# A change to a kernel

A Trainium2 kernel in raw Bass. Each change is traced through the code before it is run; then its result is given, and at the end why.

## The inputs

From the reference program:

~~~python
kernel_name = 'mk_vit_tower_d1_tok_img256_r4_03af98'
~~~

The reference program's inputs, by name, type and shape:

~~~text
x: float32 [4, 1, 1024, 64]
L0_tok_d_gamma_batched: float32 [1024, 1024]
L0_tok_Wq: float32 [64, 64]
L0_tok_bq: float32 [64]
L0_tok_Wk: float32 [64, 64]
L0_tok_bk: float32 [64]
L0_tok_Wv: float32 [64, 64]
L0_tok_bv: float32 [64]
L0_tok_Wo: float32 [64, 64]
L0_tok_bo: float32 [64]
L0_tok_prelu_a: float32 []
L0_attn_qkv_w: float32 [64, 192]
L0_attn_qkv_b: float32 [192]
L0_attn_proj_w: float32 [64, 64]
L0_attn_proj_b: float32 [64]
L0_attn_rpb_table: float32 [127, 8]
L0_ffn_gamma: float32 [64]
L0_ffn_beta: float32 [64]
L0_ffn_Wr: float32 [64, 8]
L0_ffn_br: float32 [8]
L0_ffn_W1: float32 [8, 64, 128]
L0_ffn_b1: float32 [8, 128]
L0_ffn_W2: float32 [8, 128, 64]
L0_ffn_b2: float32 [8, 64]
~~~

## The kernel

This version passes the check below. Parts that the changes do not touch are left out, as marked.

~~~python
import math
import numpy as np
import concourse.bass as bass
from concourse import mybir
from contextlib import ExitStack
def vit_tower_kernel(nc, x_t, gamma_t, tok_pack, aug_pack, up_pack, wide_pack, b2_rows, rpb_rev, out):
    fp32 = mybir.dt.float32
    bf16 = mybir.dt.bfloat16
    ALU = mybir.AluOpType
    ACT = mybir.ActivationFunctionType
    AX = mybir.AxisListType.X
    P = 128
    D, N_ALL = x_t.shape
    T = gamma_t.shape[0]
    B = N_ALL // T
    NT = T // P
    HALF = T // 2
    NH, RPB = rpb_rev.shape
    DH = D // NH
    G = B * NH
    PARTS = 3
    E = b2_rows.shape[0] // PARTS
    HID = wide_pack.shape[0]
    TERMS = 6
    ROWS = TERMS * DH
    UPPER = P // 2
    MAXROWS = ROWS + PARTS
    RING = 4
    VC = 32
    FW = 2 * P
    CH = 512
    NCH = N_ALL // CH
    WARM = (5, 2, 2)
    EPS = 1e-5
    SCALE = float(DH) ** -0.5
    LOWEST = -3.0e38
    UNITS = B * E
    PHASES = (slice(0, 1), slice(1, B - 1), slice(B - 1, B))
    TILES = tuple(slice(p.start * NT, p.stop * NT) for p in PHASES)
    ds = bass.ds
    qk_scratch = nc.dram_tensor("qk_parts", [2, G, DH, TERMS, T], bf16).ap()
    v_scratch = nc.dram_tensor("v_padded", [G, P, NT * VC], fp32).ap()
    o_scratch = nc.dram_tensor("outputs", [G, VC, T], fp32).ap()
    r_scratch = nc.dram_tensor("inverse_sums", [G, T], fp32).ap()
    m_scratch = nc.dram_tensor("maxima", [2, P * VC], bf16).ap()
    f_scratch = nc.dram_tensor("bias_parts", [G, PARTS, FW], bf16).ap()
    out_v = out.rearrange("(n p) d -> p n d", p=P)
    ctx = ExitStack()
    with ctx:
        def sb(name, shape, dt):
            return ctx.enter_context(nc.sbuf_tensor(name, shape, dt))
        def sem(name):
            return ctx.enter_context(nc.semaphore(name))
        gamma_sb = sb("gamma_sb", [P, NT, T], fp32)
        x_rows = sb("x_rows", [P, N_ALL], fp32)
        tok_w = sb("tok_w", [P, tok_pack.shape[1]], fp32)
        A = D + 1
        wq_t, wk_t, wv_t = (tok_w[:, A * i:A * i + D] for i in range(3))
        bq_c, bk_c, bv_c = (tok_w[:, A * i + D:A * (i + 1)] for i in range(3))
        wo_s = tok_w[0:D, 3 * A:3 * A + D]
        w_fold = sb("w_fold", [P, P + 3 * D], fp32)
        wk_d, wq_d, wvo, vo_b = (w_fold[:, a:z] for a, z in ((0, P), (P, P + D), (P + D, P + 2 * D), (P + 2 * D, P + 3 * D)))
        bv_b = sb("bv_b", [D, P], fp32)
        qkv_w = sb("qkv_w", [P, 3 * D], fp32)
        qkv_b = sb("qkv_b", [1, 3 * D], fp32)
        qk_bias = sb("qk_bias", [P, 1], fp32)
        av_b = sb("av_b", [D, P], fp32)
        UPS = E * HID
        up_w = sb("up_w", [P, UPS + VC], fp32)
        wide_w = sb("wide_w", [P, wide_pack.shape[1]], fp32)
        w2_s = wide_w[:, 0:E * D].rearrange("p (e d) -> p e d", e=E)
        bo_b = wide_w[:, E * D:E * D + D]
# ... lines 73 to 86 left out
        f_p = sb("f_p", [NH, PARTS, FW], bf16)
        ident = sb("ident", [P, P], fp32)
        ident_b = sb("ident_b", [P, P], bf16)
        flip_b = sb("flip_b", [P, P], bf16)
        pick = sb("pick", [P, E, HID], bf16)
        rank = sb("rank", [P, B * NT, E], fp32)
        ones_done = sb("ones_done", [P, 1], fp32)
        zeros = sb("zeros", [P, NT], fp32)
        half_pow = sb("half_pow", [P, NT], fp32)
        qk_scale = sb("qk_scale", [P, 1], fp32)
        k_t = sb("k_t", [P, 2, T], fp32)
        q_t = sb("q_t", [P, 2, HALF], fp32)
        v_s = sb("v_s", [P, 2, NT, D], fp32)
        gated = sb("gated", [P, 2, T], fp32)
        ret_t = sb("ret_t", [P, HALF], fp32)
        y_s = sb("y_s", [P, NT, D], fp32)
        neg_s = sb("neg_s", [P, NT, D], fp32)
        h_all = sb("h_all", [P, B * NT, D], fp32)
        xc = sb("xc", [P, 2, NT, D], fp32)
        sq = sb("sq", [P, NT, D], fp32)
        hn = sb("hn", [P, 2, NT, D], fp32)
        mean = sb("mean", [P, 2, NT], fp32)
# ... lines 109 to 125 left out
        SQ = VC
# ... lines 127 to 157 left out
        ps = ctx.enter_context(nc.psum_tensor("ps", [P, 8, 512], fp32))
# ... lines 159 to 167 left out
        consts_ready = sem("consts_ready")
        ident_ready = sem("ident_ready")
        warm_ready = sem("warm_ready")
        bv_spread = sem("bv_spread")
        tables_ready = sem("tables_ready")
        pads_ready = sem("pads_ready")
        f_ready = sem("f_ready")
        b2_ready = sem("b2_ready")
        f_stored = sem("f_stored")
        folded = sem("folded")
        folded_copied = sem("folded_copied")
        k_projected = sem("k_projected")
        k_copied = sem("k_copied")
        q_projected = sem("q_projected")
        q_copied = sem("q_copied")
        v_projected = sem("v_projected")
        v_copied = sem("v_copied")
        tok_scored = sem("tok_scored")
        tok_gated = sem("tok_gated")
        tok_summed = sem("tok_summed")
        ret_copied = sem("ret_copied")
        y_turned = sem("y_turned")
        y_read = sem("y_read")
        h_ready = sem("h_ready")
        xc_ready = sem("xc_ready")
# ... lines 193 to 261 left out
        N_OPERANDS = 5
        N_MAX_ROWS = 16
        S1A, S2A, PVB = 0, 4, 7
        def key_bank(s, j):
            return S2A + (2 if j else s % 2)
        Q_TERMS = (slice(0, 3), slice(3, 6, 2), slice(4, 5))
        K_TERMS = (slice(2, 5), slice(0, 6, 5), slice(1, 2))
        def proj_bank(b):
            return 2 if b < B - 1 else 7
        def turn_bank(n):
            return 7 if n == B - 1 else 5
        def up_bank(k):
            return 0 if k % 2 else 2
        block = ctx.enter_context(nc.Block())
        @block.sync
        def _(sp):
            def load_twice(to, of, done):
                for j in range(2):
                    sp.dma_start(to[D * j:D * (j + 1), :], of).then_inc(done, 16)
            def load_x(b):
                cols = slice(T * b, T * (b + 1))
                load_twice(x_rows[:, cols], x_t[:, cols], x_loaded[b])
# ... lines 284 to 315 left out
            def load_values(g, u):
                sp.dma_start(v_ring[:, u, :, :],
                             v_scratch[ds(g, 1), :, :].rearrange("o p n -> (o p) n")).then_inc(values_loaded[u], 16)
# ... lines 319 to 328 left out
            def store_output(copied, par, g, u):
                sp.wait_ge(o_copied[u], copied)
                sp.dma_start(o_scratch[ds(g, 1), :, :].rearrange("o x (j q) -> o j x q", j=4), o_t[:, par, :]
                             ).then_inc(o_stored[par], 16)
            def load_sums(b):
                sp.dma_start(sums[:, b, :], o_scratch[NH * b:NH * (b + 1), DH, :].rearrange("h (r q) -> h r q", q=D)
                             ).then_inc(sums_loaded[b // (B - 1)], 16)
                for j in range(2):
                    sp.dma_start(ao_all[D * j:D * (j + 1), b, :],
                                 o_scratch[NH * b:NH * (b + 1), 0:DH, HALF * j:HALF * (j + 1)]
                                 ).then_inc(ao_loaded[b // (B - 1)], 16)
            def store_inverse(b):
                sp.wait_ge(sums_inverted, b + 1)
                sp.dma_start(r_scratch[NH * b:NH * (b + 1), :].rearrange("h (r q) -> (h r) q", q=D), inverse[:, b, :]
                             ).then_inc(inverse_stored[b // (B - 1)], 16)
            def load_inverse(b):
                sp.wait_ge(inverse_stored[b // (B - 1)], 16 * (1 if b == B - 1 else B - 1))
                for j in range(2):
                    of = r_scratch[NH * b:NH * (b + 1), HALF * j:HALF * (j + 1)]
                    sp.dma_start(inv_all[D * j:D * (j + 1), b, :],
                                 of.rearrange("h (o q) -> h o q", o=1).to_broadcast([NH, DH, HALF])
                                 ).then_inc(ao_loaded[b // (B - 1)], 16)
            for b in range(B):
                def store_parts(i, parts):
                    for qk, terms in enumerate((Q_TERMS, K_TERMS)):
                        to = qk_scratch[qk, NH * b:NH * (b + 1), :, terms[i], :].rearrange("h d c t -> (h d) c t")
                        sp.dma_start(to, parts[D * qk:D * qk + D, :].rearrange("r (c t) -> r c t", c=1).to_broadcast(
                            [D, to.shape[1], T])).then_inc(qk_stored[i], 16)
                sp.wait_ge(qk_h_ready, b + 1)
                store_parts(0, qk_h)
# ... lines 359 to 393 left out
                    def outputs_and_values():
                        if not (first and u == 0):
                            store_output(it + (2 if u else 1), (u - 1) % 2, it * RING + (u - 1), (u - 1) % RING)
                        if loads:
                            load_values(it * RING + (u - 1 + RING), (u - 1) % RING)
# ... lines 399 to 429 left out
        def _(pool):
            seq = [0]
            def after(ins):
                seq[0] += 1
                ins.then_inc(pool_seq, 1)
                pool.wait_ge(pool_seq, seq[0])
            gp = nc.gpsimd
            def ones_where(m, base, pattern, mult):
                return gp.affine_select(out=m, in_=m, compare_op=ALU.not_equal, fill=1.0, base=base,
                                        pattern=pattern, channel_multiplier=mult)
            after(gp.memset(ident[:, :], 0.0))
            ones_where(ident[:, :], 0, [[-1, P]], 1).then_inc(ident_ready, 1)
            for m, value in ((f_diff[:, :], 0.0), (b2_p[:, :, :, :], 0.0),
                             (k_ring[UPPER // 2:UPPER, :, :], 1.0), (k_ring[UPPER + UPPER // 2:P, :, :], 1.0)):
# ... lines 444 to 459 left out
            pool.wait_ge(wide_loaded, 16)
            pool.wait_ge(ident_ready, 1)
            gp.tensor_scalar(proj_diag[:, :], ident[0:D, 0:D], proj_b[0:D, :], None, ALU.mult).then_inc(diag_ready, 1)
            pool.wait_ge(tables_ready, 1)
            def power(n):
                par = n % 2
                pool.wait_ge(vare_ready, n + 1)
                gp.tensor_tensor(rstd[:, par, :], vare[:, par, :], half_pow[:, :], ALU.pow).then_inc(rstd_ready, 1)
            for n in range(B):
                power(n)
            def bias_residual(b):
                h_b = h_all[:, NT * b:NT * (b + 1), :]
                pool.wait_ge(bias_kept, 1)
                pool.wait_ge(xc_ready, b + 1)
                gp.tensor_tensor(h_b, h_b, proj_bb[:, :].rearrange("p (m d) -> p m d", m=1).to_broadcast([P, NT, D]),
                                 ALU.add).then_inc(h_biased, 1)
            def split_maxima(g2, v):
                g = g2 * 2 + v
# ... lines 478 to 481 left out
                def step(n, ins):
                    ins.then_inc(max_seq, 1)
                    pool.wait_ge(max_seq, k + n)
# ... lines 485 to 500 left out
            def scale_attention(b):
                pool.wait_ge(ao_loaded[b // (B - 1)], 4 * 16 * (1 if b == B - 1 else B - 1))
                gp.tensor_tensor(ao_all[:, b, :], ao_all[:, b, :], inv_all[:, b, :], ALU.mult).then_inc(ao_scaled, 1)
            def square_late(b):
                n = B + b
                pool.wait_ge(xc_ready, n + 1)
                pool.wait_ge(var_ready, n)
                gp.tensor_tensor(sq[:, :, :], xc[:, n % 2, :, :], xc[:, n % 2, :, :], ALU.mult).then_inc(sq_ready, 1)
            def exp_gap(h):
                pool.wait_ge(gap_ready, h + 1)
                gp.tensor_tensor(e_gap[:, TILES[h]], e_base[:, TILES[h]], gap[:, TILES[h]], ALU.pow
                                 ).then_inc(e_gap_ready, 1)
# ... lines 513 to 524 left out
        def _(act):
            A = nc.scalar
            def square(n):
                act.wait_ge(xc_ready, n + 1)
                act.wait_ge(var_ready, n)
                A.activation(sq[:, :, :], xc[:, n % 2, :, :], ACT.Square).then_inc(sq_ready, 1)
            def flat(a, b, rows=P):
                return ps[0:rows, a:b, :].rearrange("p a n -> p (a n)")
            def leave_k(b):
                act.wait_ge(k_projected, b + 1)
                if b >= 2:
                    act.wait_ge(tok_scored, (b - 1) * NT)
                A.activation(k_t[:, b % 2, :], flat(5, 7), ACT.Identity, bias=bk_c).then_inc(k_copied, 1)
            def leave_q(b):
                act.wait_ge(q_projected, b + 1)
                if b >= 2:
                    act.wait_ge(tok_scored, (b - 1) * NT)
                A.activation(q_t[:, b % 2, :], ps[:, 7, :], ACT.Identity, bias=bq_c).then_inc(q_copied, 1)
            def leave_ret(n):
                act.wait_ge(tok_summed, (n + 1) * NT)
                act.wait_ge(y_turned, n)
                A.activation(ret_t[:, :], ps[:, 4, :], ACT.Copy).then_inc(ret_copied, 1)
            def leave_hn(n):
                act.wait_ge(hn_turned, n + 1)
                act.wait_ge(vv_done, n)
                A.activation(hn_t[:, :], ps[:, turn_bank(n), :], ACT.Copy).then_inc(hn_t_copied, 1)
            def high_part(n):
                act.wait_ge(qk_done, n + 1)
                act.wait_ge(bias_copied, 2)
                act.wait_ge(qk_stored[0], n * 2 * 16)
                A.activation(qk_h[:, :], flat(5, 7), ACT.Identity, bias=qk_bias[:, 0:1]).then_inc(qk_h_ready, 1)
            def middle_part(n):
                act.wait_ge(qk_r_ready, n + 1)
                act.wait_ge(qk_stored[1], n * 2 * 16)
                A.activation(qk_m[:, :], qk_rest[:, :], ACT.Copy).then_inc(qk_m_ready, 1)
            def leave_vv(n):
                act.wait_ge(vv_done, n + 1)
                act.wait_ge(v_stored, n * 16)
                for j in range(2):
                    last = A.activation(
                        v_pad[:, :, NT // 2 * j:NT // 2 * (j + 1), 0:DH].rearrange("p h m c -> p m h c"),
                        ps[:, 5 + j, 0:HALF // 2].rearrange("p (m h c) -> p m h c", h=NH, c=DH), ACT.Copy)
                last.then_inc(v_pad_ready, 1)
            act.wait_ge(folded, 1)
            A.activation(w_fold[:, :], ps[:, 3, 0:P + 3 * D], ACT.Copy).then_inc(folded_copied, 1)
            leave_k(0)
            leave_q(0)
            for b in range(B):
                if b >= 1:
                    leave_ret(b - 1)
                if b >= 2:
                    leave_hn(b - 2)
                    high_part(b - 2)
                    middle_part(b - 2)
                    leave_vv(b - 2)
                if b + 1 < B:
                    leave_k(b + 1)
                    leave_q(b + 1)
                if b == 0:
                    act.wait_ge(bias_turned, 1)
                    act.wait_ge(tables_ready, 1)
                    A.activation(qk_bias[:, :], ps[:, 7, 0:1], ACT.Identity, scale=qk_scale[:, 0:1]).then_inc(bias_copied, 1)
                    A.activation(av_b[:, :], ps[0:D, 7, P:2 * P], ACT.Copy).then_inc(bias_copied, 1)
                    act.wait_ge(bias_spread, 1)
                    A.activation(proj_bb[:, :], ps[:, 7, 2 * P:2 * P + D], ACT.Copy).then_inc(bias_kept, 1)
                if b >= 1:
                    square(b - 1)
# ... lines 592 to 601 left out
            def output_copy(it, g, u):
                v = (u - 1) % RING
                act.wait_ge(pv_done[3], g * (NT // 4) + 1)
                act.wait_ge(o_stored[v % 2], it * 32 + 16 * (-1, 0, 0, 1)[u] + 1)
                A.activation(o_t[:, v % 2, :], ps[:, PVB, 0:2 * P], ACT.Copy).then_inc(o_copied[v], 1)
            def attend_act(it, first, last):
                for u in range(RING):
# ... lines 609 to 626 left out
            def gelu(k):
                act.wait_ge(up_done, k + 1)
                if k >= 2:
                    act.wait_ge(hid_scaled, k - 1)
                bank, e = up_bank(k), k % E
                A.activation(hid[:, k % 2, :], ps[:, bank:bank + 2, :].rearrange("p a n -> p (a n)"),
                             ACT.Gelu, bias=b1_s[:, e:e + 1]).then_inc(gelu_done, 1)
            def leave_ye(b):
                act.wait_ge(down_done, E * (b + 1))
                act.wait_ge(ffn_done, b)
                if b < B - 1:
                    A.activation(ye_t, ps[:, 6, :], ACT.Copy).then_inc(ye_copied, 1)
                    return
                for i in range(2):
                    cols = slice(HALF // 2 * i, HALF // 2 * (i + 1))
                    A.activation(ye_t[:, cols], ps[:, 6, cols], ACT.Copy).then_inc(ye_copied, 1)
            def norm_copy(b):
                act.wait_ge(xn_turned, b + 1)
                A.activation(xf[:, b, :], ps[:, 7, :], ACT.Identity, scale=gam_c, bias=bet_c).then_inc(xf_ready, 1)
            def logits_copy(b):
                act.wait_ge(routed, b + 1)
                act.wait_ge(lg_turned, 2)
                A.activation(lg_t[0:UPPER, 0, :], ps[0:UPPER, 7, :], ACT.Copy).then_inc(lg_t_copied, 1)
            def weights_copy(h):
                batches = PHASES[h]
                n = batches.stop - batches.start
                act.wait_ge(w_turned, h + 1)
                A.activation(wt[:, batches, :].rearrange("p b n -> p (b n)"), ps[:, 7, :].bitcast(bf16)[:, 0:n * HALF],
                             ACT.Copy).then_inc(w_t_copied, n)
            WITHIN = {E - 1: (weights_copy, 1), E + 1: (leave_ye, 0), E + 4: (norm_copy, B - 1),
                      E + 6: (logits_copy, B - 1), 2 * E + 1: (leave_ye, 1), 2 * E + 5: (weights_copy, 2),
# ... lines 658 to 668 left out
        def _(dve):
            V = nc.vector
            def chain(counter, base):
                count = [0]
                def step(ins):
                    count[0] += 1
                    ins.then_inc(counter, 1)
                    dve.wait_ge(counter, base + count[0])
                return step
            V.memset(sq[:, :, :], 0.0).then_inc(warm_ready, 1)
            dve.wait_ge(tok_w_loaded, 2 * 16)
            V.tensor_copy(bv_b[:, :], bv_c[0:D, :].to_broadcast([D, P])).then_inc(bv_spread, 1)
            V.memset(half_pow[:, :], -0.5)
            V.memset(zeros[:, :], 0.0)
            V.memset(qk_scale[0:D, :], SCALE)
            V.memset(qk_scale[D:P, :], 1.0).then_inc(tables_ready, 1)
            for e in range(E):
                V.memset(rank[:, :, e:e + 1], float(E - e))
            def small_tables():
                dve.wait_ge(aug_loaded, 3 * 16)
                V.tensor_scalar(qkv_w[:, 0:D], qkv_w[:, 0:D], SCALE, None, ALU.mult).then_inc(qk_scaled, 1)
                dve.wait_ge(small_loaded, 3 * 16)
                dve.wait_ge(pads_ready, 1)
# ... lines 692 to 704 left out
            def over_d(m):
                return m.rearrange("p (m o) -> p m o", o=1).to_broadcast([P, NT, D])
            def norm_center(src, n):
                par = n % 2
                step = chain(norm_seq, 2 * n)
                step(V.tensor_reduce(mean[:, par, :], src, AX, ALU.add))
                step(V.tensor_scalar(nmean[:, par, :], mean[:, par, :], -1.0 / D, None, ALU.mult))
                V.tensor_tensor(xc[:, par, :, :], src, over_d(nmean[:, par, :]), ALU.add).then_inc(xc_ready, 1)
            def norm_var(n):
                par = n % 2
                dve.wait_ge(sq_ready, n + 1)
                V.tensor_reduce(var[:, par, :], sq[:, :, :], AX, ALU.add).then_inc(var_ready, 1)
                dve.wait_ge(var_ready, n + 1)
                V.tensor_scalar(vare[:, par, :], var[:, par, :], 1.0 / D if n < B else (1.0 + EPS) / D,
                                EPS if n < B else EPS * EPS, ALU.mult, ALU.add).then_inc(vare_ready, 1)
            def norm_scale(n):
                par = n % 2
                dve.wait_ge(rstd_ready, n + 1)
                dve.wait_ge(xc_ready, n + 1)
                V.tensor_tensor(hn[:, par, :, :].rearrange("p (c j) d -> p j c d", j=2),
                                xc[:, par, :, :].rearrange("p (j c) d -> p j c d", j=2),
                                rstd[:, par, :].rearrange("p (j c o) -> p j c o", j=2, o=1
                                                          ).to_broadcast([P, 2, NT // 2, D]),
                                ALU.mult).then_inc(hn_ready, 1)
            def row_max(g, s, par):
                dve.wait_ge(s1_ready, g * NT + (s + 1))
                bank = S1A + 2 * (s % 2)
                V.tensor_reduce(nmax[:, par, s:s + 1], ps[:, bank:bank + 2, :].rearrange("p a n -> p (a n)"),
                                AX, ALU.max, negate=True).then_inc(s1_reduced[s % 2], 1)
            def turn_maxima(n, par, sent):
                dve.wait_ge(max_split, n + 1)
                if sent is not None:
                    for j in range(2):
                        dve.wait_ge(max_rows[sent[0]][j], sent[1])
                V.transpose(max_t[:, par, :], max_p[:, par, :]).then_inc(max_turned[par], 1)
            def gate(b, s):
                at = b * NT + s
                if b == 0 and s % 2 == 0:
                    dve.wait_ge(gamma_loaded[s // 2], 16)
                dve.wait_ge(tok_scored, at + 1)
                if at >= 2:
                    dve.wait_ge(tok_summed, at - 1)
                V.tensor_tensor(gated[:, s % 2, :], ps[:, 2 * (s % 2):2 * (s % 2) + 2, :].rearrange("p a n -> p (a n)"),
                                gamma_sb[:, s, :], ALU.mult).then_inc(tok_gated, 1)
            def leave_v(b):
                dve.wait_ge(v_projected, b + 1)
                if b == 0:
                    dve.wait_ge(folded_copied, 1)
                if b >= 2:
                    dve.wait_ge(tok_summed, (b - 1) * NT)
                V.tensor_tensor(v_s[:, b % 2, :, :].rearrange("p (j c) d -> p j c d", j=2),
                                ps[:, 5:7, 0:HALF // 2].rearrange("p j (c d) -> p j c d", d=D),
                                vo_b.rearrange("p (a c d) -> p a c d", a=1, c=1).to_broadcast([P, 2, NT // 2, D]),
                                ALU.add).then_inc(v_copied, 1)
            def activate(n):
                h_n = h_all[:, NT * n:NT * (n + 1), :]
                dve.wait_ge(y_turned, n + 1)
                if n == 0:
                    dve.wait_ge(wide_loaded, 16)
                bo_m = bo_b.rearrange("p (a b d) -> p a b d", a=1, b=1).to_broadcast([P, NT // 2, 2, D])
                V.tensor_tensor(y_s[:, :, :].rearrange("p (j c) d -> p c j d", j=2),
                                ps[:, 7, :].rearrange("p (c j d) -> p c j d", j=2, d=D), bo_m,
                                ALU.add).then_inc(y_read, 1)
                dve.wait_ge(y_read, n + 1)
                V.tensor_scalar(neg_s[:, :, :], y_s[:, :, :], 0.0, alpha, ALU.min, ALU.mult).then_inc(y_seq, 1)
                dve.wait_ge(y_seq, n + 1)
                V.scalar_tensor_tensor(out=h_n, in0=y_s[:, :, :], scalar=0.0, in1=neg_s[:, :, :],
                                       op0=ALU.max, op1=ALU.add).then_inc(h_ready, 1)
            def first_center(n):
                dve.wait_ge(h_ready, n + 1)
                norm_center(h_all[:, NT * n:NT * (n + 1), :], n)
            def rest_part(n):
                dve.wait_ge(qk_h_ready, n + 1)
                dve.wait_ge(qk_l_ready, n)
                V.scalar_tensor_tensor(out=qk_rest[:, :], in0=ps[:, 5:7, :].rearrange("p a n -> p (a n)"),
                                       scalar=qk_bias[:, 0:1], in1=qk_h[:, :], op0=ALU.add,
                                       op1=ALU.subtract).then_inc(qk_r_ready, 1)
            def low_part(n):
                dve.wait_ge(qk_r_ready, n + 1)
                dve.wait_ge(qk_m_ready, n + 1)
                dve.wait_ge(qk_stored[2], n * 2 * 16)
                V.tensor_tensor(qk_l[:, :], qk_rest[:, :], qk_m[:, :], ALU.subtract).then_inc(qk_l_ready, 1)
# ... lines 787 to 806 left out
            def first_maxima(a, z):
                for i in range(a, z):
                    row_max(i // NT, i % NT, i // NT)
# ... lines 810 to 823 left out
            def invert_sums(b):
                dve.wait_ge(sums_loaded[b // (B - 1)], 16 * (1 if b == B - 1 else B - 1))
                V.reciprocal(inverse[:, b, :], sums[:, b, :]).then_inc(sums_inverted, 1)
            def add_residual(b):
                h_b = h_all[:, NT * b:NT * (b + 1), :]
                dve.wait_ge(proj_done, b + 1)
                dve.wait_ge(h_biased, b + 1)
                V.tensor_tensor(h_b, h_b, ps[:, proj_bank(b), :].rearrange("p (m d) -> p m d", d=D),
                                ALU.add).then_inc(res_seq, 1)
            def center(b):
                dve.wait_ge(res_seq, b + 1)
                norm_center(h_all[:, NT * b:NT * (b + 1), :], B + b)
            def variance(b):
                norm_var(B + b)
            def scale(b):
                norm_scale(B + b)
            def norm_affine(b):
                dve.wait_ge(xn_turned, b + 1)
                V.tensor_scalar(xf[:, b, :], ps[:, 1, :], gam_c, bet_c, ALU.mult, ALU.add).then_inc(xf_ready, 1)
            def attend_dve(it, first, last):
                for u in range(RING):
# ... lines 845 to 861 left out
            def tiles(m, h):
                return m[:, TILES[h]]
            def tiles_e(m, h):
                return m[:, TILES[h], :]
            def over_e(m, h):
                return tiles(m, h).rearrange("p (m o) -> p m o", o=1).to_broadcast([P, TILES[h].stop - TILES[h].start, E])
            def find_top(logits, top, h):
                step(V.tensor_reduce(tiles(top, h), tiles_e(logits, h), AX, ALU.max))
                step(V.tensor_tensor(tiles_e(eq, h), tiles_e(logits, h), over_e(top, h), ALU.is_equal))
            def pick_first(hot, h):
                step(V.tensor_tensor(tiles_e(eq, h), tiles_e(eq, h), tiles_e(rank, h), ALU.mult))
                step(V.tensor_reduce(tiles(rk, h), tiles_e(eq, h), AX, ALU.max))
                step(V.tensor_tensor(tiles_e(hot, h), tiles_e(rank, h), over_e(rk, h), ALU.is_equal))
            def logits_copy(h):
                rows, bank = (slice(0, P), 3) if h else (slice(0, UPPER), 0)
                dve.wait_ge(routed, 1 + 2 * h)
                V.tensor_copy(lg_t[rows, h, :], ps[rows, bank, :]).then_inc(lg_t_copied, 1)
            def logits_bias(h):
                first, n = PHASES[h].start, PHASES[h].stop - PHASES[h].start
                dve.wait_ge(lg_turned, h + 1)
                for b in range(first, first + n):
                    lg_v = ps[:, (0, 1, 7)[h], 0:2 * P * n].rearrange(
                        "p (c t x) -> p c t x", t=2 * n, x=VC)[:, :, 2 * (b - first):2 * (b - first) + 2, 0:E]
                    br_v = br_b.rearrange("p (c t e) -> p c t e", c=1, t=1).to_broadcast([P, NT // 2, 2, E])
                    V.tensor_tensor(lg[:, NT * b:NT * (b + 1), :].rearrange("p (c t) e -> p c t e", t=2), lg_v, br_v,
                                    ALU.add).then_inc(lg_read, 1)
            def first_choice(h):
                dve.wait_ge(lg_read, PHASES[h].stop)
                find_top(lg, top1, h)
                pick_first(hot1, h)
            def second_top(h):
                step(V.scalar_tensor_tensor(out=tiles_e(lg2, h), in0=tiles_e(hot1, h), scalar=LOWEST,
                                            in1=tiles_e(lg, h), op0=ALU.mult, op1=ALU.add))
                find_top(lg2, top2, h)
            def second_choice(h):
                V.tensor_tensor(tiles(gap, h), tiles(top2, h), tiles(top1, h), ALU.subtract).then_inc(gap_ready, 1)
                pick_first(hot2, h)
            def two_weights(h):
                dve.wait_ge(e_gap_ready, h + 1)
                step(V.tensor_scalar(tiles(den, h), tiles(e_gap, h), 1.0, None, ALU.add))
                step(V.reciprocal(tiles(w_top1, h), tiles(den, h)))
                step(V.tensor_tensor(tiles(w_top2, h), tiles(w_top1, h), tiles(e_gap, h), ALU.mult))
            def all_weights(h):
                step(V.tensor_tensor(tiles_e(hot1, h), tiles_e(hot1, h), over_e(w_top1, h), ALU.mult))
                step(V.tensor_tensor(tiles_e(hot2, h), tiles_e(hot2, h), over_e(w_top2, h), ALU.mult))
                step(V.tensor_tensor(tiles_e(w_full, h), tiles_e(hot1, h), tiles_e(hot2, h), ALU.add))
            def route_parts(h):
                p0, p1, p2 = (w_p[:, PHASES[h], :, :, E * i:E * (i + 1)].rearrange("p b c j e -> p (b c j) e")
                              for i in range(PARTS))
                full, rest = tiles_e(w_full, h), tiles_e(w_rest, h)
                step(V.tensor_copy(p0, full))
                step(V.tensor_tensor(rest, full, p0, ALU.subtract))
                step(V.tensor_copy(p1, rest))
                V.tensor_tensor(p2, rest, p1, ALU.subtract).then_inc(w_split, 1)
            def weights_copy(b):
                dve.wait_ge(w_turned, 1)
                V.tensor_copy(wt[:, b, :], ps[:, 0, :].bitcast(bf16)[:, 0:HALF]).then_inc(w_t_copied, 1)
            for stage, arg in ((add_residual, 0), (center, 0), (add_residual, 1), (center, 1), (variance, 0),
                               (add_residual, 2), (scale, 0), (variance, 1), (norm_affine, 0), (center, 2),
# ... lines 921 to 925 left out
            def residual(b, half):
# ... lines 927 to 933 left out
                h_v, out_h = (m.rearrange("p (j c) d -> p j c d", j=2)[:, :, cols, :]
                              for m in (h_all[:, NT * b:NT * (b + 1), :], out_s[b % 2][:, :, :]))
                V.tensor_tensor(out_h, ye_v, h_v, ALU.add).then_inc(out_ready, 1)
            WITHIN = {0: [(second_choice, 1)], 2: [(invert_sums, B - 1)], 4: [(two_weights, 1)], 5: [(all_weights, 1)],
                      6: [(route_parts, 1)], E: [(add_residual, B - 1), (center, B - 1)], E + 1: [(variance, B - 1)],
# ... lines 939 to 941 left out
            for k in range(UNITS):
# ... lines 943 to 946 left out
                V.tensor_tensor(hid_w[:, k % 2, :], hid[:, k % 2, :],
                                ps[:, 4:6, :].rearrange("p a n -> p (a n)"), ALU.mult).then_inc(hid_scaled, 1)
                for stage, arg in WITHIN.get(k, []):
                    stage(arg)
# ... lines 951 to 955 left out
        def _(pe):
            mm = nc.tensor.matmul
            def turn_four(dst_bank, src, done):
                for c in range(NT // 2):
                    last = nc.tensor.transpose(ps[:, dst_bank, P * c:P * (c + 1)], src[:, P * c:P * (c + 1)],
                                               ident[:, :])
                last.then_inc(done, 1)
            def turn(src, bank, done):
                for m in range(NT):
                    c = m % (NT // 2)
                    last = nc.tensor.transpose(ps[0:D, bank + m // (NT // 2), P * c:P * (c + 1)], src(m), ident[:, :])
                last.then_inc(done, 1)
            def warm(times):
                zero = sq[:, :, :].rearrange("p m d -> p (m d)")
                for _ in range(times):
                    mm(ps[:, 2, 0:P], zero[:, 0:P], zero[:, 0:P], start=True, stop=True)
            pe.wait_ge(warm_ready, 1)
            warm(WARM[0])
            pe.wait_ge(tok_w_loaded, 2 * 16)
            pe.wait_ge(ident_ready, 1)
            pe.wait_ge(bv_spread, 1)
            for j in range(2):
                to = ps[D * j:D * (j + 1), 3, :]
                mm(to[:, 0:P], wk_t, ident[:, :], start=True, stop=True)
                mm(to[:, P:P + D], wq_t, ident[:, 0:D], start=True, stop=True)
                mm(to[:, P + D:P + 2 * D], wv_t[0:D, :], wo_s, start=True, stop=True)
            mm(ps[:, 3, P + 2 * D:P + 3 * D], bv_b[:, :], wo_s, start=True, stop=True).then_inc(folded, 1)
            def x_half(b, j):
                return x_rows[D * j:D * (j + 1), T * b + HALF * j:T * b + HALF * (j + 1)]
            def project_k(b):
                pe.wait_ge(x_loaded[b], 2 * 16)
                if b >= 2:
                    pe.wait_ge(v_pad_ready, b - 2)
                if b >= 1:
                    pe.wait_ge(v_copied, b)
                for j in range(2):
                    last = mm(ps[:, 5 + j, :], wk_d[D * j:D * (j + 1), :], x_half(b, j), start=True, stop=True)
                last.then_inc(k_projected, 1)
            def project_q(b):
                if b >= 2:
                    pe.wait_ge(y_read, b - 1)
                for j in range(2):
                    last = mm(ps[D * j:D * (j + 1), 7, :], wq_d[D * j:D * (j + 1), :], x_half(b, j), start=True, stop=True)
                last.then_inc(q_projected, 1)
            def project_v(b):
                pe.wait_ge(k_copied, b + 1)
                for c in range(NT // 2):
                    for j in range(2):
                        last = mm(ps[:, 5 + j, D * c:D * (c + 1)], x_half(b, j)[:, P * c:P * (c + 1)],
                                  wvo[D * j:D * (j + 1), :], start=True, stop=True)
                last.then_inc(v_projected, 1)
            warm(WARM[1])
            pe.wait_ge(folded_copied, 1)
            project_k(0)
            project_q(0)
            warm(WARM[2])
            project_v(0)
            def score(at):
                b, s = at // NT, at % NT
                if s == 0:
                    pe.wait_ge(k_copied, b + 1)
                    pe.wait_ge(q_copied, b + 1)
                if at >= 2:
                    pe.wait_ge(tok_gated, at - 1)
                for j in range(2):
                    rows = slice(D * j, D * (j + 1))
                    last = mm(ps[:, 2 * (s % 2) + j, :], k_t[rows, b % 2, P * s:P * (s + 1)], q_t[rows, b % 2, :],
                              start=True, stop=True)
                last.then_inc(tok_scored, 1)
            def retain(at):
                b, s = at // NT, at % NT
                if s == 0:
                    pe.wait_ge(v_copied, b + 1)
                    pe.wait_ge(ret_copied, b)
                pe.wait_ge(tok_gated, at + 1)
                for j in range(2):
                    last = mm(ps[D * j:D * (j + 1), 4, :], v_s[:, b % 2, s, :], gated[:, s % 2, HALF * j:HALF * (j + 1)],
                              start=(s == 0), stop=(s == NT - 1))
                last.then_inc(tok_summed, 1)
            def turn_y(n):
                pe.wait_ge(ret_copied, n + 1)
                if n == 0:
                    pe.wait_ge(bias_kept, 1)
                pe.wait_ge(q_copied, min(n + 2, B))
                pe.wait_ge(y_read, n)
                turn_four(7, ret_t, y_turned)
            def turn_hn(n):
                pe.wait_ge(hn_ready, n + 1)
                if n == B - 1:
                    pe.wait_ge(y_read, B)
                else:
                    pe.wait_ge(v_copied, min(n + 3, B))
                    pe.wait_ge(v_pad_ready, n)
                for c in range(NT // 2):
                    last = nc.tensor.transpose(ps[:, turn_bank(n), P * c:P * (c + 1)],
                                               hn[:, n % 2, 2 * c:2 * c + 2, :].rearrange("p m d -> p (m d)"),
                                               ident[:, :])
                last.then_inc(hn_turned, 1)
            def project_qk(n):
                if n == 0:
                    pe.wait_ge(qk_scaled, 1)
                pe.wait_ge(hn_t_copied, n + 1)
                pe.wait_ge(v_copied, min(n + 3, B))
                pe.wait_ge(v_pad_ready, n)
                for j in range(2):
# ... lines 1061 to 1063 left out
            def project_vv(n):
                pe.wait_ge(qk_r_ready, n + 1)
                for c in range(NT // 2):
                    for j in range(2):
                        rows = slice(D * j, D * (j + 1))
                        last = mm(ps[:, 5 + j, D * c:D * (c + 1)], hn_t[rows, P * c:P * (c + 1)], qkv_w[rows, 2 * D:3 * D],
                                  start=True, stop=True)
                last.then_inc(vv_done, 1)
            def turn_bias():
                pe.wait_ge(aug_loaded, 3 * 16)
                pe.wait_ge(pads_ready, 1)
                pe.wait_ge(q_copied, 2)
                mm(ps[:, 7, 0:1], qkv_b[:, 0:2 * D], ones_f[0:1, 0:1], start=True, stop=True)
                mm(ps[0:D, 7, P:2 * P], qkv_b[:, 2 * D:3 * D], ones_f[0:1, :], start=True, stop=True
                   ).then_inc(bias_turned, 1)
            def spread_bias():
                pe.wait_ge(bias_copied, 2)
                pe.wait_ge(diag_ready, 1)
                mm(ps[:, 7, 2 * P:2 * P + D], ones_f[:, :], proj_diag[:, :], start=True, stop=False)
                mm(ps[:, 7, 2 * P:2 * P + D], av_b[:, :], proj_s[0:D, :], start=False, stop=True).then_inc(bias_spread, 1)
            def scores_by_query(g, s, u, j):
                bank = S1A + 2 * (s % 2)
                rows = slice(UPPER * j, UPPER * j + ROWS)
                return mm(ps[:, bank + j, :], q_ring[rows, u, P * s:P * (s + 1)],
                          k_ring[rows, u, HALF * j:HALF * (j + 1)], start=True, stop=(s > 0 or j == 0))
            def scores_upper(g, s, u):
                pe.wait_ge(s1_reduced[s % 2], g * (NT // 2) + s // 2)
                scores_by_query(g, s, u, 1)
            def scores_lower(g, s, u):
                bank = S1A + 2 * (s % 2)
                last = scores_by_query(g, s, u, 0)
                if s == 0:
                    for i in range(PARTS):
                        last = mm(ps[:, bank + 1, HALF - P:HALF], flip_b[:, :], x_ring[:, u, i, :],
                                  start=False, stop=(i == PARTS - 1))
                last.then_inc(s1_ready, 1)
            for at in range(2):
                score(at)
            for b in range(B):
                for s in range(NT):
                    at = b * NT + s
                    retain(at)
                    if at + 2 < B * NT:
                        score(at + 2)
                    if b >= 2 and s == 0:
                        turn_hn(b - 2)
                    if b >= 2 and s == 1:
                        project_qk(b - 2)
                    if b >= 1 and s == 2:
                        turn_y(b - 1)
                    if b >= 2 and s == 3:
                        project_vv(b - 2)
                    if b + 1 < B and s == 4:
                        project_k(b + 1)
                    if b + 1 < B and s == 5:
                        project_q(b + 1)
                    if b + 1 < B and s == 6:
                        project_v(b + 1)
                    if b == 0 and s == 6:
                        turn_bias()
                    if b == 0 and s == 7:
                        spread_bias()
            def first_scores(a, z):
                for i in range(a, z):
                    if i == 0:
                        pe.wait_ge(consts_ready, 1)
                        pe.wait_ge(tok_gated, B * NT)
                    if i % NT == 0:
                        pe.wait_ge(operands[i // NT], 16 * N_OPERANDS)
                    scores_upper(i // NT, i % NT, i // NT)
                    scores_lower(i // NT, i % NT, i // NT)
# ... lines 1135 to 1158 left out
            def values(it, g, m, u):
                if m == 0 and not (isinstance(g, int) and g == 0):
                    pe.wait_ge(o_copied[(u - 1) % RING], it + (2 if u else 1))
                for j in range(2):
                    pe.wait_ge(exp_done[j], g * NT + (m + 2))
# ... lines 1164 to 1224 left out
            WITHIN = {(2, 1): [(project_attention, 0)], (2, 2): [(project_attention, 1)],
# ... lines 1226 to 1331 left out
            WITHIN = {E - 1: (turn_weights, 1), E: (project_attention, B - 1), E + 1: (finish, 0),
# ... lines 1333 to 1347 left out
def kernel(**inputs):
# ... lines 1349 to 1354 left out
    ffn = lambda n: a["L0_ffn_" + n]
    def aug(w, bias):
        return np.concatenate([w, bias.reshape(1, -1)], axis=0)
    def twice(w):
        return np.concatenate([w.reshape(w.shape[0], -1)] * 2, axis=0)
# ... lines 1360 to 1380 left out
    for name, v in arrays.items():
        v = np.ascontiguousarray(v)
        feeds[name] = v
        args.append(nc.dram_tensor(name, v.shape, mybir.dt.from_np(v.dtype), kind="ExternalInput").ap())
    out = nc.dram_tensor("out", (x.size // x.shape[-1], x.shape[-1]), mybir.dt.float32, kind="ExternalOutput").ap()
# ... lines 1386 to 1389 left out
~~~

## The check

Each version is built for the chip and then run in the instruction-level simulator with its race detector on. The run must end, and the outputs must be finite and agree with the reference within bounds. A version can fail by a data race, a semaphore race, a deadlock, NaN or inf, wrong values, a read of memory that it has not written, or a refusal by the build. The simulator fills memory that was never written with NaN and refuses most reads of bytes that still belong to an earlier tile. The race detector takes semaphore waits and drains, with what follows from them, as order. Queue order serves between TensorE's matmuls and transposes, except in the row-tile case below; on another engine it does not order a compute instruction's write after an earlier compute instruction's read, whatever the distance. It also counts as data races, when nothing orders them, two engines on one PSUM bank and 32-partition quadrant, reads included; two matmuls from different row tiles of one tiling mode into one bank and quadrant; and two Pool instructions in which different Q7 cores both read or both write the same 16 partitions, the cores being counted from each operand's start partition. A wait on an engine's compute instruction covers its earlier compute instructions. Most reads of SBUF or PSUM bytes last written under another tensor's name are refused, padding included.

## Change 1, to the kernel above

~~~diff
--- before.py
+++ after.py
@@ -54,13 +54,14 @@
         gamma_sb = sb("gamma_sb", [P, NT, T], fp32)
         x_rows = sb("x_rows", [P, N_ALL], fp32)
         tok_w = sb("tok_w", [P, tok_pack.shape[1]], fp32)
-        A = D + 1
-        wq_t, wk_t, wv_t = (tok_w[:, A * i:A * i + D] for i in range(3))
-        bq_c, bk_c, bv_c = (tok_w[:, A * i + D:A * (i + 1)] for i in range(3))
-        wo_s = tok_w[0:D, 3 * A:3 * A + D]
-        w_fold = sb("w_fold", [P, P + 3 * D], fp32)
-        wk_d, wq_d, wvo, vo_b = (w_fold[:, a:z] for a, z in ((0, P), (P, P + D), (P + D, P + 2 * D), (P + 2 * D, P + 3 * D)))
-        bv_b = sb("bv_b", [D, P], fp32)
+        DC = D + 1
+        wq_t, wk_t, wv_t = (tok_w[:, DC * i:DC * i + D] for i in range(3))
+        bq_c, bk_c, bv_c = (tok_w[:, DC * i + D:DC * (i + 1)] for i in range(3))
+        wo_s = tok_w[0:D, 3 * DC:3 * DC + D]
+        w_fold = sb("w_fold", [P, P + 2 * DC + 1], fp32)
+        wkq_d, wvo, vo_b, kq_b = (w_fold[:, a:z] for a, z in ((0, P), (P, P + DC), (P + DC, P + 2 * DC),
+                                                              (P + 2 * DC, P + 2 * DC + 1)))
+        bv_b = sb("bv_b", [D, 2, P], fp32)
         qkv_w = sb("qkv_w", [P, 3 * D], fp32)
         qkv_b = sb("qkv_b", [1, 3 * D], fp32)
         qk_bias = sb("qk_bias", [P, 1], fp32)
@@ -95,8 +96,7 @@
         half_pow = sb("half_pow", [P, NT], fp32)
         qk_scale = sb("qk_scale", [P, 1], fp32)
         k_t = sb("k_t", [P, 2, T], fp32)
-        q_t = sb("q_t", [P, 2, HALF], fp32)
-        v_s = sb("v_s", [P, 2, NT, D], fp32)
+        v_s = sb("v_s", [P, 2, NT, DC], fp32)
         gated = sb("gated", [P, 2, T], fp32)
         ret_t = sb("ret_t", [P, HALF], fp32)
         y_s = sb("y_s", [P, NT, D], fp32)
@@ -178,8 +178,6 @@
         folded_copied = sem("folded_copied")
         k_projected = sem("k_projected")
         k_copied = sem("k_copied")
-        q_projected = sem("q_projected")
-        q_copied = sem("q_copied")
         v_projected = sem("v_projected")
         v_copied = sem("v_copied")
         tok_scored = sem("tok_scored")
@@ -268,6 +266,8 @@
         K_TERMS = (slice(2, 5), slice(0, 6, 5), slice(1, 2))
         def proj_bank(b):
             return 2 if b < B - 1 else 7
+        def v_bank(b):
+            return 5 if b else 2
         def turn_bank(n):
             return 7 if n == B - 1 else 5
         def up_bank(k):
@@ -534,12 +534,7 @@
                 act.wait_ge(k_projected, b + 1)
                 if b >= 2:
                     act.wait_ge(tok_scored, (b - 1) * NT)
-                A.activation(k_t[:, b % 2, :], flat(5, 7), ACT.Identity, bias=bk_c).then_inc(k_copied, 1)
-            def leave_q(b):
-                act.wait_ge(q_projected, b + 1)
-                if b >= 2:
-                    act.wait_ge(tok_scored, (b - 1) * NT)
-                A.activation(q_t[:, b % 2, :], ps[:, 7, :], ACT.Identity, bias=bq_c).then_inc(q_copied, 1)
+                A.activation(k_t[:, b % 2, :], flat(5, 7), ACT.Identity, bias=kq_b).then_inc(k_copied, 1)
             def leave_ret(n):
                 act.wait_ge(tok_summed, (n + 1) * NT)
                 act.wait_ge(y_turned, n)
@@ -566,9 +561,8 @@
                         ps[:, 5 + j, 0:HALF // 2].rearrange("p (m h c) -> p m h c", h=NH, c=DH), ACT.Copy)
                 last.then_inc(v_pad_ready, 1)
             act.wait_ge(folded, 1)
-            A.activation(w_fold[:, :], ps[:, 3, 0:P + 3 * D], ACT.Copy).then_inc(folded_copied, 1)
+            A.activation(w_fold[:, :], ps[:, 3, 0:P + 2 * DC + 1], ACT.Copy).then_inc(folded_copied, 1)
             leave_k(0)
-            leave_q(0)
             for b in range(B):
                 if b >= 1:
                     leave_ret(b - 1)
@@ -579,7 +573,6 @@
                     leave_vv(b - 2)
                 if b + 1 < B:
                     leave_k(b + 1)
-                    leave_q(b + 1)
                 if b == 0:
                     act.wait_ge(bias_turned, 1)
                     act.wait_ge(tables_ready, 1)
@@ -677,7 +670,8 @@
                 return step
             V.memset(sq[:, :, :], 0.0).then_inc(warm_ready, 1)
             dve.wait_ge(tok_w_loaded, 2 * 16)
-            V.tensor_copy(bv_b[:, :], bv_c[0:D, :].to_broadcast([D, P])).then_inc(bv_spread, 1)
+            V.tensor_copy(bv_b[:, 0, :], bv_c[0:D, :].to_broadcast([D, P])).then_inc(bv_spread, 1)
+            V.tensor_copy(bv_b[:, 1, :], bk_c[0:D, :].to_broadcast([D, P])).then_inc(bv_spread, 1)
             V.memset(half_pow[:, :], -0.5)
             V.memset(zeros[:, :], 0.0)
             V.memset(qk_scale[0:D, :], SCALE)
@@ -744,8 +738,11 @@
                 dve.wait_ge(tok_scored, at + 1)
                 if at >= 2:
                     dve.wait_ge(tok_summed, at - 1)
-                V.tensor_tensor(gated[:, s % 2, :], ps[:, 2 * (s % 2):2 * (s % 2) + 2, :].rearrange("p a n -> p (a n)"),
-                                gamma_sb[:, s, :], ALU.mult).then_inc(tok_gated, 1)
+                dve.wait_ge(v_copied, b + 1)
+                V.scalar_tensor_tensor(out=gated[:, s % 2, :],
+                                       in0=ps[:, 2 * (s % 2):2 * (s % 2) + 2, :].rearrange("p a n -> p (a n)"),
+                                       scalar=v_s[:, b % 2, s, D:DC], in1=gamma_sb[:, s, :], op0=ALU.add,
+                                       op1=ALU.mult).then_inc(tok_gated, 1)
             def leave_v(b):
                 dve.wait_ge(v_projected, b + 1)
                 if b == 0:
@@ -753,8 +750,8 @@
                 if b >= 2:
                     dve.wait_ge(tok_summed, (b - 1) * NT)
                 V.tensor_tensor(v_s[:, b % 2, :, :].rearrange("p (j c) d -> p j c d", j=2),
-                                ps[:, 5:7, 0:HALF // 2].rearrange("p j (c d) -> p j c d", d=D),
-                                vo_b.rearrange("p (a c d) -> p a c d", a=1, c=1).to_broadcast([P, 2, NT // 2, D]),
+                                ps[:, v_bank(b):v_bank(b) + 2, 0:DC * NT // 2].rearrange("p j (c d) -> p j c d", d=DC),
+                                vo_b.rearrange("p (a c d) -> p a c d", a=1, c=1).to_broadcast([P, 2, NT // 2, DC]),
                                 ALU.add).then_inc(v_copied, 1)
             def activate(n):
                 h_n = h_all[:, NT * n:NT * (n + 1), :]
@@ -968,18 +965,21 @@
             def warm(times):
                 zero = sq[:, :, :].rearrange("p m d -> p (m d)")
                 for _ in range(times):
-                    mm(ps[:, 2, 0:P], zero[:, 0:P], zero[:, 0:P], start=True, stop=True)
+                    mm(ps[:, 4, 0:P], zero[:, 0:P], zero[:, 0:P], start=True, stop=True)
             pe.wait_ge(warm_ready, 1)
             warm(WARM[0])
             pe.wait_ge(tok_w_loaded, 2 * 16)
-            pe.wait_ge(ident_ready, 1)
-            pe.wait_ge(bv_spread, 1)
+            pe.wait_ge(bv_spread, 2)
             for j in range(2):
                 to = ps[D * j:D * (j + 1), 3, :]
-                mm(to[:, 0:P], wk_t, ident[:, :], start=True, stop=True)
-                mm(to[:, P:P + D], wq_t, ident[:, 0:D], start=True, stop=True)
-                mm(to[:, P + D:P + 2 * D], wv_t[0:D, :], wo_s, start=True, stop=True)
-            mm(ps[:, 3, P + 2 * D:P + 3 * D], bv_b[:, :], wo_s, start=True, stop=True).then_inc(folded, 1)
+                for i in range(2):
+                    mm(to[:, D * i:D * (i + 1)], wk_t[0:D, :], wq_t[0:D, :], start=True, stop=True)
+                mm(to[:, P:P + D], wv_t[0:D, :], wo_s, start=True, stop=True)
+                mm(to[:, P + D:P + DC], wk_t[0:D, :], bq_c[0:D, :], start=True, stop=True)
+            for i in range(2):
+                mm(ps[D * i:D * (i + 1), 3, P + 2 * DC:P + 2 * DC + 1], wq_t[0:D, :], bk_c[0:D, :], start=True, stop=True)
+            mm(ps[:, 3, P + DC:P + DC + D], bv_b[:, 0, :], wo_s, start=True, stop=True)
+            mm(ps[:, 3, P + DC + D:P + 2 * DC], bv_b[:, 1, :], bq_c[0:D, :], start=True, stop=True).then_inc(folded, 1)
             def x_half(b, j):
                 return x_rows[D * j:D * (j + 1), T * b + HALF * j:T * b + HALF * (j + 1)]
             def project_k(b):
@@ -989,37 +989,32 @@
                 if b >= 1:
                     pe.wait_ge(v_copied, b)
                 for j in range(2):
-                    last = mm(ps[:, 5 + j, :], wk_d[D * j:D * (j + 1), :], x_half(b, j), start=True, stop=True)
+                    last = mm(ps[:, 5 + j, :], wkq_d[D * j:D * (j + 1), :], x_half(b, j), start=True, stop=True)
                 last.then_inc(k_projected, 1)
-            def project_q(b):
-                if b >= 2:
-                    pe.wait_ge(y_read, b - 1)
-                for j in range(2):
-                    last = mm(ps[D * j:D * (j + 1), 7, :], wq_d[D * j:D * (j + 1), :], x_half(b, j), start=True, stop=True)
-                last.then_inc(q_projected, 1)
             def project_v(b):
-                pe.wait_ge(k_copied, b + 1)
+                if b:
+                    pe.wait_ge(k_copied, b + 1)
                 for c in range(NT // 2):
                     for j in range(2):
-                        last = mm(ps[:, 5 + j, D * c:D * (c + 1)], x_half(b, j)[:, P * c:P * (c + 1)],
+                        last = mm(ps[:, v_bank(b) + j, DC * c:DC * (c + 1)], x_half(b, j)[:, P * c:P * (c + 1)],
                                   wvo[D * j:D * (j + 1), :], start=True, stop=True)
                 last.then_inc(v_projected, 1)
             warm(WARM[1])
             pe.wait_ge(folded_copied, 1)
             project_k(0)
-            project_q(0)
+            project_v(0)
             warm(WARM[2])
-            project_v(0)
             def score(at):
                 b, s = at // NT, at % NT
                 if s == 0:
                     pe.wait_ge(k_copied, b + 1)
-                    pe.wait_ge(q_copied, b + 1)
+                if at == 1:
+                    pe.wait_ge(v_copied, 1)
                 if at >= 2:
                     pe.wait_ge(tok_gated, at - 1)
                 for j in range(2):
                     rows = slice(D * j, D * (j + 1))
-                    last = mm(ps[:, 2 * (s % 2) + j, :], k_t[rows, b % 2, P * s:P * (s + 1)], q_t[rows, b % 2, :],
+                    last = mm(ps[:, 2 * (s % 2) + j, :], k_t[rows, b % 2, P * s:P * (s + 1)], x_half(b, j),
                               start=True, stop=True)
                 last.then_inc(tok_scored, 1)
             def retain(at):
@@ -1029,14 +1024,13 @@
                     pe.wait_ge(ret_copied, b)
                 pe.wait_ge(tok_gated, at + 1)
                 for j in range(2):
-                    last = mm(ps[D * j:D * (j + 1), 4, :], v_s[:, b % 2, s, :], gated[:, s % 2, HALF * j:HALF * (j + 1)],
+                    last = mm(ps[D * j:D * (j + 1), 4, :], v_s[:, b % 2, s, 0:D], gated[:, s % 2, HALF * j:HALF * (j + 1)],
                               start=(s == 0), stop=(s == NT - 1))
                 last.then_inc(tok_summed, 1)
             def turn_y(n):
                 pe.wait_ge(ret_copied, n + 1)
                 if n == 0:
                     pe.wait_ge(bias_kept, 1)
-                pe.wait_ge(q_copied, min(n + 2, B))
                 pe.wait_ge(y_read, n)
                 turn_four(7, ret_t, y_turned)
             def turn_hn(n):
@@ -1072,7 +1066,6 @@
             def turn_bias():
                 pe.wait_ge(aug_loaded, 3 * 16)
                 pe.wait_ge(pads_ready, 1)
-                pe.wait_ge(q_copied, 2)
                 mm(ps[:, 7, 0:1], qkv_b[:, 0:2 * D], ones_f[0:1, 0:1], start=True, stop=True)
                 mm(ps[0:D, 7, P:2 * P], qkv_b[:, 2 * D:3 * D], ones_f[0:1, :], start=True, stop=True
                    ).then_inc(bias_turned, 1)
@@ -1115,8 +1108,6 @@
                         project_vv(b - 2)
                     if b + 1 < B and s == 4:
                         project_k(b + 1)
-                    if b + 1 < B and s == 5:
-                        project_q(b + 1)
                     if b + 1 < B and s == 6:
                         project_v(b + 1)
                     if b == 0 and s == 6:
~~~

### Trace

1. Hunks, in order.
- `A` becomes `DC = D + 1`. `w_fold` goes from `P + 3*D` to `P + 2*DC + 1` columns, with views `wkq_d`, `wvo`, `vo_b`, `kq_b`. `bv_b` becomes `[D, 2, P]`.
- `q_t` goes, and `v_s` gets DC columns per tile.
- Semaphores `q_projected` and `q_copied` go.
- `v_bank(b)` is 2 for b=0, else 5.
- ACT: `leave_k` takes bias `kq_b`, `leave_q` goes, and the fold copy is narrower.
- DVE: a second spread copy into `bv_b`. `gate` waits `v_copied` and uses a pointer scalar. `leave_v` reads `v_bank` and DC columns.
- PE: warm moves to bank 4, the `ident_ready` wait goes, and the fold matmuls are new. `project_q` goes, `project_v(0)` writes banks 2 and 3 without the `k_copied` wait, and `score` reads `x_half`. `retain` slices 0:D, and the `q_copied` waits go from `turn_y` and `turn_bias`.

2. Sizes. The halves imply D=64, P=128 and DC=65; `y_s` viewed from one 512-column bank gives NT=8, T=1024 and HALF=512. `w_fold` has 128+130+1=259 columns: wkq_d 0:128, wvo 128:193, vo_b 193:258, kq_b 258:259. SBUF shrinks: `q_t` frees 4096 bytes per partition, against 64 more for `v_s` and 512 more for `bv_b`, while `w_fold` loses 61 columns.

3. Is every column of bank 3 written before the fold copy? For each j, `to[:, D*i:D*(i+1)]` fills 0:128, then 128:192, then `to[:, P+D:P+DC]` fills 192. `kq_b` is written at 258 on partitions 0:64 and 64:128. The M=128 matmuls fill 193:257 and 257:258. That covers 0:259 on all 128 partitions. Each has `start=True`; the Trainium skill's PSUM page says this clears bits and not data, so columns already written survive. All have K=64 at row 0, so one row tile writes the bank.

4. Is the algebra right? The old `mm(to, wk_t, ident)` transposed wk_t, so wk_t is [out, in]. The new product is M[i,i'] = sum_o wk[o,i] wq[o,i']. `project_k` contracts i, leaving i' on partitions, and `score` contracts i' with x of the queries. This gives x_s M x_q. The bias terms are:
- bk·(Wq x_q), served by kq_b = wq^T bk added per i' in `leave_k`.
- bq·(Wk x_s), column 192 of wvo, landing in column D of `v_s` per key.
- bk·bq, column 257, which is the last column of `vo_b`.

All four terms are present. The gate computes (score + scalar) * gamma. The scalar is `v_s[:, b%2, s, D:DC]`, on key partitions. `project_v` puts half j, tile c at bank v_bank+j, and the j,c view makes s = 4j+c, which matches `k_t` columns P*s.

5. Does `score` pick the right queries? `x_half(b, j)` is rows 64j:64j+64 and columns T*b+512j. Old `q_t` rows for j came from the same slice. `load_twice` puts x on both halves, and `project_k(b)` waited `x_loaded[b]` on this engine.

6. Is `bv_b` ordered? DVE writes halves 0 and 1, each incrementing `bv_spread`, and PE waits for 2. The bk source rows 0:64 sit in `tok_w`, loaded before `tok_w_loaded` 32.

7. `kq_b` is read by ACT directly after ACT writes `w_fold`. Is that stale? `leave_k(0)` waits `k_projected` 1. `project_k(0)` was issued after PE waited `folded_copied` 1, so the wait chain covers the write.

8. Banks 2 and 3 at the start. Warm no longer uses bank 2. `project_v(0)` writes 2 (row tile 0) and 3 (row tile 1). ACT's read of bank 3 ended before `folded_copied`, which PE waited on; that also covers the fold's earlier row tile. DVE's `leave_v(0)` reads 2 and 3 after `v_projected` 1. `score(0)` writes banks 0 and 1. `score(1)` writes 2 and 3, after `if at == 1: pe.wait_ge(v_copied, 1)`, with row tile j again in bank 2+j. No collision.

9. Bank 4. Warm uses K=128 there, then `retain(0)` with `start=True` and K=128. ACT first reads it after `tok_summed` 8. Queue order between the TensorE writes serves.

10. Banks 5 and 6. Does `project_v(0)` without `k_copied` overwrite them? It goes to 2 and 3. `project_k(1)` waits `v_copied` 1; does that cover ACT's read of K(0)? PE waited `k_copied` 1 in `score(0)`. For b≥1, `project_v(b)` waits `k_copied` b+1, and `project_k(b+1)` waits `v_copied` b+1. The width is 65*8//2 = 260 columns, within a bank.

11. Bank 7 after the `q_copied` waits go. `turn_bias` is now its first user. `turn_y(0)` waits `bias_kept` 1, which follows ACT's three reads. Later `turn_y(n)` waits `y_read` n. `turn_hn(B-1)` waits `y_read` B. No unguarded reader is left.

12. Does PE read `ident` unordered now? Its first printed use is `turn_y(0)` at b=1. PE waited `diag_ready` 1 in `spread_bias`, and Pool issued that instruction after `pool.wait_ge(ident_ready, 1)`. The order follows transitively. The fold no longer reads `ident`.

13. Reuse. `leave_v(b)` for b≥2 waits `tok_summed` (b-1)*8. Each `retain` waited the gate of its tile, so the old scalar reads of that slot are over. `leave_k(b)` waits `tok_scored` likewise. At b=2 both values are 8, covering all tiles of batch 0. The scalar's own read-after-write on DVE is held by the new `v_copied` wait.

14. Progress. At b=0: `project_k(1)` at s=4, `score(8)` at s=6 waits `k_copied` 2, which ACT issues as `leave_k(1)` before waiting on `bias_turned`; then `project_v(1)`. A middle b is the same, with `leave_ret(b-1)` ahead of it, and at b=2 also `leave_hn(b-2)`, `high_part(b-2)`, `middle_part(b-2)` and `leave_vv(b-2)`. The last b skips both projections. `gate(b, 0)` needs `leave_v(b)` earlier in the DVE stream, since it would otherwise wait on itself. The DVE loop calling them is left out. The old code only proves `leave_v(b)` came before `gate(b, 2)`, through `tok_summed`. This stays the main open point; no printed line shows the reverse.

15. Operands. `scalar_tensor_tensor` has one PSUM tensor input, an SBUF tensor and an fp32 [P,1] scalar, all starting at partition 0. That satisfies the single-PSUM-input rule, and the two SBUF operands share a quadrant. The N=1 matmuls write fp32 PSUM.

16. Are `x_rows` bytes reused during the token phase? Reads now last until the final `score`. No printed line writes them under the name `x_rows` after the loads; possible views in left-out lines are not guessed at.

17. Weighing. No fault follows from the printed lines. The riskiest new access is `project_v(0)` into banks 2 and 3, closed by `pe.wait_ge(v_copied, 1)` in `score(1)` and the earlier `folded_copied` wait. What remains is the unseen DVE call order and small fp32 rounding from the folded product. The forecast is a pass.

Verdict before the run: it passes the check (chance of passing: 84 in 100).

### Result

The version passed the check. It also gave the right result on a Trainium2 chip.

## Why change 1 passed

A near version failed with a data race:

~~~text
PsumBankConflict: PSUM bank conflict (core 0): DVE READ(ps) and the earlier PE WRITE(ps) both use PSUM bank 2, partitions 0-31, and nothing orders them: the earlier instruction is PE instruction #31 and engine DVE is only synchronized with PE instructions through #29.
Prior Instruction I-2681 :  PE Matmult out=[dt.float32@ps_set+1024:[[4096, 128], [1, 128]]] in=[dt.float32@sq_set:[[512, 128], [1, 128]], dt.float32@sq_set:[[512, 128], [1, 128]]] start_tensor_calc=True stop_tensor_calc=True tile_size=(128, 128) tile_position=(0, 0) 
[cut]
~~~

From that version to this one:

~~~diff
--- before.py
+++ after.py
@@ -966,5 +966,5 @@
                 zero = sq[:, :, :].rearrange("p m d -> p (m d)")
                 for _ in range(times):
-                    mm(ps[:, 2, 0:P], zero[:, 0:P], zero[:, 0:P], start=True, stop=True)
+                    mm(ps[:, 4, 0:P], zero[:, 0:P], zero[:, 0:P], start=True, stop=True)
             pe.wait_ge(warm_ready, 1)
             warm(WARM[0])
~~~

`project_v(0)` now writes banks 2 and 3, because `v_bank` gives 2 for batch 0, and it now stands before `warm(WARM[2])`. With warm in bank 2, those last two warm matmuls would follow the values into the bank that `leave_v(0)` reads. Of PE's increments DVE waits only for `v_projected` 1, set by the last value matmul.

The message fits this count. PE issues 5 warm, 12 fold, 2 warm, 2 `project_k` and 8 `project_v` matmuls, ending at #29. The conflicting write is #31, the second matmul of `warm(WARM[2])`, with `sq` as input and bank 2 as output. DVE was synchronized only through #29. The message does not name the DVE instruction; it is likely `leave_v(0)`.

`mm(ps[:, 4, 0:P], ...)` removes the conflict. Bank 4 is next written by `retain(0)` on the same PE queue with `start=True`, and ACT reads it only after `tok_summed` 8. The other side of banks 2 and 3 is held by `pe.wait_ge(v_copied, 1)` in `score(1)`.

The deciding rule, that two engines on one PSUM bank and 32-partition quadrant must be ordered, comes from the PSUM skill page and the message. The page reports a hardware error and wrong or dropped data for such overlaps on trn2. The near version on a chip: not run.

The trace in hindsight. Steps 8 and 9 decided it: "Warm no longer uses bank 2", and queue order with `start=True` makes bank 4 safe. Step 8 does not spell out that `warm(WARM[2])` now follows `project_v(0)`, which is what makes the bank move necessary.

Recounted: 259 fold columns, 260 value columns per bank, and both reuse waits at 8 for b=2.

Step 14 left the DVE call order open, since those lines are left out, and step 16 left possible reuse of `x_rows` open. The pass settles both for the checker, and the right result on the chip agrees.

To carry over. When a change moves live data into a PSUM bank, or moves a producer ahead of dummy matmuls, check every dummy matmul issued after that producer: the consumer's wait covers only PE instructions up to the one that increments its semaphore.
